# A change to a kernel

A Trainium2 kernel in raw Bass. Each change is traced through the code before it is run; then its result is given, and at the end why.

## The inputs

From the reference program:

~~~python
kernel_name = 'mk_adaln_ffn_d1_seqx_r2_c54201'
_drawn_inputs = setup_inputs
def setup_inputs(seed: int=0):
    np.random.seed(seed)
    _w = jnp.asarray
    def _rec_inputs():
        import jax
        import jax.numpy as jnp
        _rk = jax.random.key(seed)
        x = -0.000125 + 0.9999 * jax.random.normal(jax.random.fold_in(_rk, 1), (8, 512, 1024), jnp.float32)
        _lenS = 512 - jax.random.randint(jax.random.fold_in(_rk, 7), (8,), 0, max(1, 512 // 4) + 1, jnp.int32)
        _lenS2 = 512 - jax.random.randint(jax.random.fold_in(_rk, 8), (8,), 0, max(1, 512 // 4) + 1, jnp.int32)
        cond_2048 = 0.000782532 + 0.100527 * jax.random.normal(jax.random.fold_in(_rk, 11), (8, 1024), jnp.float32)
        return (x, cond_2048)
    x, cond_2048 = _rec_inputs()
    def _L0_cond_setup():
        import jax, jax.numpy as jnp
        import numpy as np
        key = jax.random.key(seed)
        k1, k2, k3 = jax.random.split(key, 3)
        B, L, D, K = (4, 2048, 1024, 4)
        x = jax.random.normal(k1, (B, L, D), dtype=jnp.float32)
        w = jax.random.normal(k2, (K, 1, D), dtype=jnp.float32) * 0.1
        b = jax.random.normal(k3, (D,), dtype=jnp.float32) * 0.1
        return {'x': x, 'w': w, 'b': b}
    _L0_cond_all = _L0_cond_setup()
    _L0_cond_in = {k: v for k, v in _L0_cond_all.items() if k in ('b',)}
    del _L0_cond_all
    def _L0_ffn_setup():
        import jax, jax.numpy as jnp
        import numpy as np
        B, S, H, E = (2, 2048, 1024, 8)
        key = jax.random.key(seed)
        k1, k2, k3 = jax.random.split(key, 3)
        x = jax.random.normal(k1, (B, S, H), dtype=jnp.float32)
        w_router = jax.random.normal(k2, (E, H), dtype=jnp.float32) * (1.0 / np.sqrt(H))
        w_experts = jax.random.normal(k3, (E, H, H), dtype=jnp.float32) * (1.0 / np.sqrt(H))
        return {'x': x, 'w_router': w_router, 'w_experts': w_experts}
    _L0_ffn_all = _L0_ffn_setup()
    _L0_ffn_in = {k: v for k, v in _L0_ffn_all.items() if k in ('w_router', 'w_experts')}
    del _L0_ffn_all
    return {'x': x, 'cond_2048': cond_2048, 'L0_cond_b': _L0_cond_in['b'], 'L0_ffn_w_router': _L0_ffn_in['w_router'], 'L0_ffn_w_experts': _L0_ffn_in['w_experts']}
def setup_inputs(seed=0):
    import zlib
    import numpy as np
    out = dict(_drawn_inputs(seed))
    spreads = {}
    factors = {}
    for name, (base, spread) in spreads.items():
        noise = np.random.default_rng([zlib.crc32(name.encode()), seed]).standard_normal(out[name].shape)
        drawn = base * np.exp(spread * noise) if base else spread * noise
        out[name] = jnp.asarray(drawn.astype(out[name].dtype))
    for name, factor in factors.items():
        out[name] = (out[name] * factor).astype(out[name].dtype)
    return out
~~~

## The kernel

This version passes the check below.

~~~python
from contextlib import ExitStack
import numpy as np
import concourse.bass as bass
from concourse import mybir
ALU = mybir.AluOpType
ACT = mybir.ActivationFunctionType
AX = mybir.AxisListType
F32 = mybir.dt.float32
F32R = mybir.dt.float32r
BF16 = mybir.dt.bfloat16
I32 = mybir.dt.int32
U32 = mybir.dt.uint32
P = 128
BATCH, SEQ, H, TAPS, EXPERTS = 8, 512, 1024, 8, 8
TOKENS = BATCH * SEQ
HC = H // P
TILES = TOKENS // P
PAD = TAPS - 1
HALF = 512
GROUP = 2
GROUPS = BATCH // GROUP
TPG = GROUP * SEQ // P
MOST_SLOTS = (TOKENS + EXPERTS * (P - 1)) // P
RING = 2
ROUNDS = -(-MOST_SLOTS // RING)
SLOTS = ROUNDS * RING + 1
HI, LO = 0, 1
WBUFS = 2
RAW = HC
W_SIZE = 2 * HC * H
PE_COUNT = [0, 0, 5, 5, 0, 0, 4, 4]
PE_TAPS = [list(range(n)) for n in PE_COUNT]
ACT_TAP = TAPS - 1
DVE_TAPS = [[k for k in range(TAPS) if k >= n and (n or k != ACT_TAP)] for n in PE_COUNT]
PE_CHUNKS = [c for c in range(HC) if PE_COUNT[c]]
N_PE = len(PE_CHUNKS)
assert N_PE % 2 == 0
DIAG = {ck: n for n, ck in enumerate((c, k) for c in range(HC) for k in PE_TAPS[c])}
LAG = 4
C_IDENT, C_BEFORE, C_ONES, C_IOTA = 0, P, 2 * P, 3 * P
C_FIRST = 4 * P
C_SLOT = C_FIRST + EXPERTS
C_TILE = C_SLOT + SLOTS
C_ROW = C_TILE + TILES
C_SPLIT = C_ROW + 1
C_CARRY = C_SPLIT + TILES
N_CONST = C_CARRY + EXPERTS * TILES
def shape_constants():
    c = np.zeros((P, N_CONST), np.float32)
    c[:, C_IDENT:C_IDENT + P] = np.eye(P)
    c[:, C_BEFORE:C_BEFORE + P] = np.triu(np.ones((P, P)), 1)
    c[:, C_ONES:C_ONES + P] = 1.0
    c[:, C_IOTA:C_IOTA + P] = np.arange(P)
    c[:, C_FIRST:C_FIRST + EXPERTS] = EXPERTS - np.arange(EXPERTS)
    c[:, C_SLOT:C_SLOT + SLOTS] = np.arange(SLOTS)
    c[:, C_TILE:C_TILE + TILES] = np.arange(TILES) + 1
    c[:, C_ROW] = np.arange(P)
    c[:, C_SPLIT:C_SPLIT + TILES] = P * np.arange(TILES)
    c[:, C_CARRY:C_CARRY + EXPERTS * TILES] = (np.arange(EXPERTS * TILES) % TILES > 0)
    return c
def dve_schedule():
    lanes = [[(c, k) for c in range(n, HC, 2) for k in DVE_TAPS[c]] for n in range(2)]
    order, last, done = [], {}, {}
    for n in range(max(map(len, lanes))):
        for lane in lanes:
            if n < len(lane):
                c, k = lane[n]
                order.append((c, k, last.get(c)))
                last[c] = len(order) - 1
                done[c] = len(order)
    return order, done
DVE_ORDER, DVE_DONE = dve_schedule()
DVE_PER_GROUP = len(DVE_ORDER)
def build(nc, x_t, x_rows, conv_w, conv_b, router, experts, consts, out):
    ctx = ExitStack()
    with ctx:
        def sb(name, shape, dt=F32):
            return ctx.enter_context(nc.sbuf_tensor(name, shape, dt))
        def sem(name):
            return ctx.enter_context(nc.semaphore(name))
        y_dram = nc.dram_tensor("y_dram", [TOKENS, H], F32, kind="Internal").ap()
        x_size, y_size = HC * GROUP * (PAD + SEQ), HC * GROUP * SEQ
        w_at = -(-nc.sbuf_base // 32) * 32
        w_all = sb("w_all", [P, max(WBUFS * W_SIZE, (WBUFS - 1) * W_SIZE + x_size + y_size)], F32R)
        assert nc.sbuf_base >= w_at + 4 * WBUFS * W_SIZE
        conv_at = w_at + 4 * (WBUFS - 1) * W_SIZE
        x_sb = nc.alloc_sbuf_tensor_at("x_sb", [P, HC, GROUP, PAD + SEQ], F32, offset=conv_at)
        y_t = nc.alloc_sbuf_tensor_at("y_t", [P, HC, GROUP, SEQ], F32, offset=conv_at + 4 * x_size)
        w_raw = sb("w_raw", [P, RAW, H])
        rows = sb("rows", [P, 2 * RING, H])
        y_row, x_row = rows[:, 0:RING, :], rows[:, RING:2 * RING, :]
        stage = [rows[:, 2 * n:2 * n + 2, :].rearrange("p a n -> p (a n)").rearrange("p (j n) -> p j n", j=TPG)
                 for n in range(2)]
        ys_at = -(-nc.sbuf_base // 32) * 32
        ys = sb("ys", [P, 2, RING, HC, P], F32R)
        assert len(DIAG) * P <= 2 * RING * HC * P and nc.sbuf_base >= ys_at + 4 * 2 * RING * HC * P
        diag = nc.alloc_sbuf_tensor_at("diag", [P, len(DIAG), P], F32, offset=ys_at)
        cst = sb("cst", [P, N_CONST])
        taps = sb("taps", [P, HC, TAPS])
        bias = sb("bias", [P, HC])
        wr = sb("wr", [P, HC, EXPERTS])
        logits = sb("logits", [P, TILES, EXPERTS])
        top = sb("top", [P, TILES])
        pick = sb("pick", [P, TILES, EXPERTS])
        place = sb("place", [P, EXPERTS, TILES])
        chosen = sb("chosen", [P, TILES, EXPERTS], BF16)
        before = sb("before", [P, 2 * P], BF16)
        scan = sb("scan", [P, EXPERTS, TILES])
        small = sb("small", [P, 6, EXPERTS])
        many = sb("many", [P, EXPERTS, TILES])
        pos = sb("pos", [P, TILES])
        pos_i = sb("pos_i", [P, 3, TILES], I32)
        slot_cmp = sb("slot_cmp", [P, SLOTS, EXPERTS])
        slot_f = sb("slot_f", [P, SLOTS])
        slot_expert = sb("slot_expert", [P, SLOTS], I32)
        slot_first = sb("slot_first", [P, SLOTS], I32)
        ids = sb("ids", [P, 4, SLOTS])
        ids_i = sb("ids_i", [P, SLOTS], I32)
        idx = sb("idx", [P, 2, RING], I32)
        last_round = sb("last_round", [P, 3], I32)
        full_rounds = sb("full_rounds", [P, 1], I32)
        w_sb = w_all[:, 0:WBUFS * W_SIZE]
        ident = cst[:, C_IDENT:C_IDENT + P]
        x_flat = x_sb[:, :, :, :].rearrange("p c b s -> p (c b s)")
        nA, nB = TILES * P // 2, TILES * SLOTS
        row_hot = x_flat[:, 0:nA].bitcast(BF16).rearrange("p (t r) -> p t r", t=TILES)
        slot_hot = x_flat[:, nA:nA + nB].bitcast(BF16).rearrange("p (t s) -> p t s", t=TILES)
        slot_eq = x_flat[:, nA + nB:nA + 2 * nB].rearrange("p (t s) -> p t s", t=TILES)
        ps = ctx.enter_context(nc.psum_tensor("ps", [P, 8, HALF], F32))
        conv_ps = [ps[:, 2 * n:2 * n + 2, :] for n in range(2)]
        logit_ps = ps[:, 4, 0:TILES * EXPERTS].rearrange("p (t e) -> p t e", t=TILES)
        rank_ps = ps[:, 0, 0:EXPERTS * TILES]
        total_ps = ps[:, 1, 0:EXPERTS * TILES]
        ids_ps = ps[:, 2, 0:2 * SLOTS]
        turn_ps = [ps[:, 6 + h, :] for h in range(2)]
        turn_both = ps[:, 6:8, :].rearrange("p a n -> p (a n)")
        out_ps = [ps[:, 2 * k:2 * k + 2, :].rearrange("p a n -> p (a n)") for k in range(RING)]
        taps_in = sem("taps_in")
        bias_in = sem("bias_in")
        const_in = sem("const_in")
        router_in = sem("router_in")
        before_ready = sem("before_ready")
        diag_ready = sem("diag_ready")
        pads_zero = sem("pads_zero")
        x_in = [sem(f"x_in{c}") for c in range(HC)]
        conv_mm = sem("conv_mm")
        conv_seed = sem("conv_seed")
        taps_done = sem("taps_done")
        turned = sem("turned")
        turn_copied = sem("turn_copied")
        logit_done = sem("logit_done")
        y_out = [sem(f"y_out{n}") for n in range(2)]
        route_step = sem("route_step")
        chosen_ready = sem("chosen_ready")
        ranked = sem("ranked")
        slot_known = sem("slot_known")
        hot_ready = sem("hot_ready")
        row_hot_ready = sem("row_hot_ready")
        ids_done = sem("ids_done")
        slots_ready = sem("slots_ready")
        ids_ready = sem("ids_ready")
        raw_in = [sem(f"raw_in{n}") for n in range(RAW)]
        w_hi = sem("w_hi")
        w_split = sem("w_split")
        idx_ready = sem("idx_ready")
        dma_allowed = sem("dma_allowed")
        y_got = [sem(f"y_got{n}") for n in range(RING)]
        x_got = [sem(f"x_got{n}") for n in range(RING)]
        ys_turned = sem("ys_turned")
        ys_hi = sem("ys_hi")
        ys_lo = sem("ys_lo")
        gemm_done = sem("gemm_done")
        res_done = sem("res_done")
        row_out = [sem(f"row_out{n}") for n in range(RING)]
        block = ctx.enter_context(nc.Block())
        HOT = 8
        LOW_SECOND = 4
        def pe_units(g, c):
            return g * N_PE + sum(m <= c for m in PE_CHUNKS)
        @block.sync
        def _(sp):
            def load_x(g, c):
                src = x_t[g, c] if isinstance(g, int) else x_t[bass.ds(g, 1), c].rearrange("g p b s -> (g p) b s")
                sp.dma_start(x_sb[:, c, :, PAD:], src).then_inc(x_in[c], 16)
            def load_raw(e, c, first):
                if not first:
                    sp.wait_ge(w_split, e * HC + (c + 1 - RAW))
                src = (experts[e, :, c, :] if isinstance(e, int)
                       else experts[bass.ds(e, 1), :, c, :].rearrange("e p f -> (e p) f"))
                sp.dma_start(w_raw[:, c % RAW, :], src).then_inc(raw_in[c % RAW], 16)
            def store_y(g, m):
                sp.wait_ge(turn_copied, (g * HC + 2 * m + 2) * 2)
                sp.dma_start(y_dram[bass.ds(g * (TPG * P), TPG * P), 2 * m * P:(2 * m + 2) * P]
                             .rearrange("(j p) n -> p j n", p=P), stage[m % 2]).then_inc(y_out[m % 2], 16)
            sp.dma_start(taps[:, :, :], conv_w).then_inc(taps_in, 16)
            load_x(0, 0)
            sp.dma_start(bias[:, :], conv_b).then_inc(bias_in, 16)
            load_x(0, 1)
            sp.dma_start(cst[:, :], consts).then_inc(const_in, 16)
            load_x(0, 2)
            sp.dma_start(wr[:, :, :], router).then_inc(router_in, 16)
            for c in range(3, HC):
                load_x(0, c)
            for c in range(HC):
                load_raw(0, c, True)
            with sp.Fori(0, GROUPS - 1) as g:
                for c in range(HC):
                    sp.wait_ge(taps_done, g * DVE_PER_GROUP + DVE_DONE[c])
                    load_x(g + 1, c)
                    if c % 2 == 1 and c > 2:
                        store_y(g, (c - 3) // 2)
                store_y(g, HC // 2 - 1)
            for m in range(HC // 2):
                store_y(GROUPS - 1, m)
            with sp.Fori(1, EXPERTS) as e:
                for c in range(HC):
                    load_raw(e, c, False)
        @block.scalar
        def _(act):
            act.wait_ge(taps_in, 16)
            act.wait_ge(bias_in, 16)
            act.wait_ge(pads_zero, 1)
            def seed(g, c, first):
                if not first:
                    act.wait_ge(logit_done, (g - 1) * HC + c + 1)
                if PE_COUNT[c]:
                    act.wait_ge(conv_mm, pe_units(g, c))
                    nc.scalar.activation(y_t[:, c, :, :], conv_ps[PE_CHUNKS.index(c) % 2], ACT.Identity,
                                         bias=bias[:, c:c + 1]).then_inc(conv_seed, 1)
                else:
                    act.wait_ge(x_in[c], (g + 1) * 16)
                    nc.scalar.activation(y_t[:, c, :, :], x_sb[:, c, :, ACT_TAP:ACT_TAP + SEQ], ACT.Identity,
                                         bias=bias[:, c:c + 1], scale=taps[:, c, ACT_TAP:ACT_TAP + 1]).then_inc(conv_seed, 1)
            def copy_out(g, c, first):
                for h in range(2):
                    act.wait_ge(turned, (g * HC + c) * 2 + h + 1)
                    if c % 2 == 0 and h == 0 and not (first and c < 4):
                        act.wait_ge(y_out[c // 2 % 2], g * 32 + c // 4 * 16)
                    nc.scalar.copy(stage[c // 2 % 2][:, 4 * h:4 * h + 4, c % 2 * P:(c % 2 + 1) * P],
                                   turn_ps[h].rearrange("p (j n) -> p j n", j=TPG // 2)).then_inc(turn_copied, 1)
            def high(e, buf, c):
                act.wait_ge(raw_in[c % RAW], (e * (HC // RAW) + (c // RAW + 1)) * 16)
                nc.scalar.copy(w_sb[:, bass.ds(buf * W_SIZE + c * H, H)], w_raw[:, c % RAW, :]).then_inc(w_hi, 1)
            for c in range(HC):
                seed(0, c, True)
                if c >= LAG:
                    copy_out(0, c - LAG, True)
            for c in range(HC):
                high(0, 0, c)
            with act.Fori(1, GROUPS) as g:
                for c in range(HC):
                    seed(g, c, False)
                    copy_out(g - (c < LAG), (c - LAG) % HC, False)
            for c in range(LAG, HC):
                copy_out(GROUPS - 1, c, False)
            act.wait_ge(ids_ready, 1)
            for c in range(HC):
                high(1, 1, c)
            act.wait_ge(slots_ready, 1)
            def slot(i, k, first):
                t = i * RING + k
                act.wait_ge(ys_turned, t + 1)
                if not first:
                    act.wait_ge(gemm_done, i * RING + (k + 1 - RING))
                nc.scalar.copy(ys[:, HI, k, :, :].rearrange("p c s -> p (c s)"), turn_both).then_inc(ys_hi, 1)
                if first and k == 0:
                    return
                new = act.value_load(slot_first[0:1, bass.ds(t - 1, 1)], min_val=0, max_val=1)
                with act.If(new == 1):
                    e = act.value_load(slot_expert[0:1, bass.ds(t - 1, 1)], min_val=1, max_val=EXPERTS - 2)
                    act.wait_ge(gemm_done, t - 1)
                    for c in range(HC):
                        high(e + 1, (e + 1) % WBUFS, c)
            for k in range(RING):
                slot(0, k, True)
            last = act.value_load(last_round[0:1, 2:3], min_val=0, max_val=ROUNDS - 1)
            with act.Fori(1, ROUNDS) as i:
                with act.If(i < last + 1):
                    for k in range(RING):
                        slot(i, k, False)
        @block.vector
        def _(dve):
            nc.vector.memset(x_sb[:, :, :, 0:PAD], 0.0).then_inc(pads_zero, 1)
            dve.wait_ge(taps_in, 16)
            dve.wait_ge(pads_zero, 1)
            with dve.Fori(0, GROUPS) as g:
                for c, k, before in DVE_ORDER:
                    if before is None:
                        dve.wait_ge(x_in[c], (g + 1) * 16)
                        dve.wait_ge(conv_seed, g * HC + c + 1)
                    else:
                        dve.wait_ge(taps_done, g * DVE_PER_GROUP + before + 1)
                    y = y_t[:, c, :, :]
                    nc.vector.scalar_tensor_tensor(out=y, in0=x_sb[:, c, :, k:k + SEQ], scalar=taps[:, c, k:k + 1],
                                                   in1=y, op0=ALU.mult, op1=ALU.add).then_inc(taps_done, 1)
            def low(e, buf, c):
                dve.wait_ge(w_hi, e * HC + c + 1)
                nc.vector.tensor_tensor(w_sb[:, bass.ds(buf * W_SIZE + (HC + c) * H, H)], w_raw[:, c % RAW, :],
                                        w_sb[:, bass.ds(buf * W_SIZE + c * H, H)].bitcast(F32), ALU.subtract
                                        ).then_inc(w_split, 1)
            steps = [0]
            def step(ins):
                steps[0] += 1
                ins.then_inc(route_step, 1)
                dve.wait_ge(route_step, steps[0])
            def per_token(a):
                return a.unsqueeze(2).to_broadcast([P, TILES, EXPERTS])
            def per_tile(a):
                return a.unsqueeze(1).to_broadcast([P, TILES, EXPERTS])
            dve.wait_ge(logit_done, GROUPS * HC)
            step(nc.vector.tensor_copy(logits[:, :, :], logit_ps))
            step(nc.vector.tensor_reduce(top[:, :], logits[:, :, :], AX.X, ALU.max))
            step(nc.vector.tensor_tensor(pick[:, :, :], logits[:, :, :], per_token(top[:, :]), ALU.is_equal))
            step(nc.vector.tensor_tensor(pick[:, :, :], pick[:, :, :], per_tile(cst[:, C_FIRST:C_FIRST + EXPERTS]), ALU.mult))
            step(nc.vector.tensor_reduce(top[:, :], pick[:, :, :], AX.X, ALU.max))
            step(nc.vector.tensor_scalar(top[:, :], top[:, :], 1.0, None, ALU.max))
            nc.vector.tensor_tensor(chosen[:, :, :], per_token(top[:, :]), per_tile(cst[:, C_FIRST:C_FIRST + EXPERTS]),
                                    ALU.is_equal).then_inc(chosen_ready, 1)
            dve.wait_ge(ranked, 1)
            flat = scan[:, :, :].rearrange("p e t -> p (e t)")
            step(nc.vector.tensor_tensor_scan(flat, cst[:, C_CARRY:C_CARRY + EXPERTS * TILES], total_ps, 0.0, ALU.mult, ALU.add))
            step(nc.vector.tensor_tensor(many[:, :, :], scan[:, :, TILES - 1].unsqueeze(2).to_broadcast([P, EXPERTS, TILES]),
                                         cst[:, C_SPLIT:C_SPLIT + TILES].unsqueeze(1).to_broadcast([P, EXPERTS, TILES]),
                                         ALU.is_gt))
            step(nc.vector.tensor_reduce(small[:, 2, :], many[:, :, :], AX.X, ALU.add))
            step(nc.vector.tensor_scalar(small[:, 2, :], small[:, 2, :], 1.0, None, ALU.max))
            end, start = small[:, 0, :], small[:, 3, :]
            step(nc.vector.tensor_tensor_scan(end, cst[:, C_ONES:C_ONES + EXPERTS], small[:, 2, :], 0.0, ALU.mult, ALU.add))
            step(nc.vector.tensor_tensor(start, end, small[:, 2, :], ALU.subtract))
            step(nc.vector.scalar_tensor_tensor(out=place[:, :, :], in0=start.unsqueeze(2).to_broadcast([P, EXPERTS, TILES]),
                                                scalar=float(P), in1=scan[:, :, :], op0=ALU.mult, op1=ALU.add))
            step(nc.vector.tensor_tensor(place[:, :, :].rearrange("p e t -> p (e t)"), rank_ps,
                                         place[:, :, :].rearrange("p e t -> p (e t)"), ALU.add))
            step(nc.vector.tensor_tensor(pick[:, :, :], place[:, :, :].rearrange("p e t -> p t e"), chosen[:, :, :], ALU.mult))
            step(nc.vector.tensor_reduce(pos[:, :], pick[:, :, :], AX.X, ALU.add))
            step(nc.vector.tensor_copy(pos_i[:, 0, :], pos[:, :]))
            step(nc.vector.tensor_scalar(pos_i[:, 1, :], pos_i[:, 0, :], P - 1, None, ALU.bitwise_and))
            step(nc.vector.tensor_scalar(pos_i[:, 2, :], pos_i[:, 0, :], 7, None, ALU.logical_shift_right))
            nc.vector.tensor_tensor(slot_eq, pos_i[:, 2, :].unsqueeze(2).to_broadcast([P, TILES, SLOTS]),
                                    cst[:, C_SLOT:C_SLOT + SLOTS].unsqueeze(1).to_broadcast([P, TILES, SLOTS]),
                                    ALU.is_equal).then_inc(slot_known, 1)
            dve.wait_ge(slot_known, 1)
            nc.vector.tensor_scalar(slot_hot[:, :, 0:SLOTS], slot_eq, cst[:, C_ROW:C_ROW + 1], None, ALU.mult
                                    ).then_inc(hot_ready, 1)
            for t in range(0, TILES, HOT):
                nc.vector.tensor_tensor(row_hot[:, t:t + HOT, :], pos_i[:, 1, t:t + HOT].unsqueeze(2).to_broadcast([P, HOT, P]),
                                        cst[:, C_IOTA:C_IOTA + P].unsqueeze(1).to_broadcast([P, HOT, P]), ALU.is_equal
                                        ).then_inc(row_hot_ready, 1)
            dve.wait_ge(ids_done, 1)
            step(nc.vector.tensor_copy(ids[:, 0:2, :].rearrange("p a s -> p (a s)"), ids_ps))
            step(nc.vector.tensor_scalar(ids[:, 2, :], ids[:, 1, :], 0.5, float(2 * TOKENS), ALU.is_lt, ALU.mult))
            step(nc.vector.scalar_tensor_tensor(out=ids[:, 3, :], in0=ids[:, 1, :], scalar=float(P), in1=ids[:, 0, :],
                                                op0=ALU.mult, op1=ALU.add))
            nc.vector.scalar_tensor_tensor(out=ids_i[:, :], in0=ids[:, 3, :], scalar=float(-P), in1=ids[:, 2, :],
                                           op0=ALU.add, op1=ALU.add).then_inc(ids_ready, 1)
            def per_slot(a, n):
                return a.unsqueeze(1).to_broadcast([P, SLOTS, n])
            def slots(n):
                return cst[:, C_SLOT:C_SLOT + SLOTS].unsqueeze(2).to_broadcast([P, SLOTS, n])
            step(nc.vector.tensor_tensor(slot_cmp[:, :, :], slots(EXPERTS), per_slot(end, EXPERTS), ALU.is_ge))
            step(nc.vector.tensor_reduce(slot_f[:, :], slot_cmp[:, :, :], AX.X, ALU.add))
            step(nc.vector.tensor_scalar(slot_expert[:, :], slot_f[:, :], float(EXPERTS - 1), None, ALU.min))
            step(nc.vector.tensor_tensor(slot_cmp[:, :, 0:EXPERTS - 2], slots(EXPERTS - 2),
                                         per_slot(start[:, 1:EXPERTS - 1], EXPERTS - 2), ALU.is_equal))
            step(nc.vector.tensor_reduce(slot_f[:, :], slot_cmp[:, :, 0:EXPERTS - 2], AX.X, ALU.add))
            step(nc.vector.tensor_copy(slot_first[:, :], slot_f[:, :]))
            step(nc.vector.tensor_copy(last_round[:, 0:1], end[:, EXPERTS - 1:EXPERTS]))
            step(nc.vector.tensor_scalar(last_round[:, 1:2], last_round[:, 0:1], -1.0, None, ALU.add))
            step(nc.vector.tensor_scalar(full_rounds[:, :], last_round[:, 0:1], RING.bit_length() - 1, None,
                                         ALU.logical_shift_right))
            nc.vector.tensor_scalar(last_round[:, 2:3], last_round[:, 1:2], RING.bit_length() - 1, None, ALU.logical_shift_right
                                    ).then_inc(slots_ready, 1)
            for c in range(LOW_SECOND):
                low(1, 1, c)
            dve.wait_ge(slots_ready, 1)
            def residual(i, k):
                dve.wait_ge(gemm_done, i * RING + k + 1)
                dve.wait_ge(x_got[k], (i + 1) * 16)
                nc.vector.tensor_tensor(x_row[:, k, :], out_ps[k], x_row[:, k, :], ALU.add).then_inc(res_done, 1)
            def slot(i, k, first):
                t = i * RING + k
                dve.wait_ge(ys_hi, t + 1)
                nc.vector.tensor_tensor(ys[:, LO, k, :, :].rearrange("p c s -> p (c s)"), turn_both,
                                        ys[:, HI, k, :, :].rearrange("p c s -> p (c s)").bitcast(F32), ALU.subtract
                                        ).then_inc(ys_lo, 1)
                if first and k == 0:
                    for c in range(LOW_SECOND, HC):
                        low(1, 1, c)
                    return
                if not first:
                    residual(i - 1, k)
                new = dve.value_load(slot_first[0:1, bass.ds(t - 1, 1)], min_val=0, max_val=1)
                with dve.If(new == 1):
                    e = dve.value_load(slot_expert[0:1, bass.ds(t - 1, 1)], min_val=1, max_val=EXPERTS - 2)
                    for c in range(HC):
                        low(e + 1, (e + 1) % WBUFS, c)
            for k in range(RING):
                slot(0, k, True)
            last = dve.value_load(last_round[0:1, 2:3], min_val=0, max_val=ROUNDS - 1)
            full = dve.value_load(full_rounds[0:1, 0:1], min_val=0, max_val=ROUNDS)
            with dve.Fori(1, ROUNDS) as i:
                with dve.If(i < last + 1):
                    for k in range(RING):
                        slot(i, k, False)
            residual(last, 0)
            with dve.If(last < full):
                residual(last, 1)
        @block.tensor
        def _(pe):
            pe.wait_ge(const_in, 16)
            pe.wait_ge(router_in, 16)
            pe.wait_ge(pads_zero, 1)
            def conv(g, c, first):
                n = PE_CHUNKS.index(c)
                if first:
                    pe.wait_ge(diag_ready, 1 + DIAG[c, PE_TAPS[c][-1]])
                pe.wait_ge(x_in[c], (g + 1) * 16)
                if not (first and n < 2):
                    back = PE_CHUNKS[n - 2 if n >= 2 else N_PE - 1 - (N_PE - 1 - n) % 2]
                    pe.wait_ge(conv_seed, (g if n >= 2 else g - 1) * HC + back + 1)
                for b in range(GROUP):
                    for k in PE_TAPS[c]:
                        mm = nc.tensor.matmul(conv_ps[n % 2][:, b, :], diag[:, DIAG[c, k], :], x_sb[:, c, b, k:k + SEQ],
                                              start=(k == PE_TAPS[c][0]), stop=(k == PE_TAPS[c][-1]))
                mm.then_inc(conv_mm, 1)
            def add_logits(g, c):
                pe.wait_ge(taps_done, g * DVE_PER_GROUP + DVE_DONE[c])
                y = y_t[:, c, :, :].rearrange("p b s -> p (b s)")
                for j in range(TPG):
                    mm = nc.tensor.matmul(ps[:, 4, bass.ds((g * TPG + j) * EXPERTS, EXPERTS)], y[:, j * P:(j + 1) * P],
                                          wr[:, c, :], start=(c == 0 and j == 0), stop=(c == HC - 1 and j == TPG - 1),
                                          skip_group_check=True)
                mm.then_inc(logit_done, 1)
            def turn_y(g, c, first):
                y = y_t[:, c, :, :].rearrange("p b s -> p (b s)")
                for h in range(2):
                    if not (first and c == 0):
                        pe.wait_ge(turn_copied, (g * HC + c) * 2 + h - 1)
                    for q in range(TPG // 2):
                        j = h * (TPG // 2) + q
                        tr = nc.tensor.transpose(turn_ps[h][:, q * P:(q + 1) * P], y[:, j * P:(j + 1) * P], ident)
                    tr.then_inc(turned, 1)
            for c in range(HC):
                if PE_COUNT[c]:
                    conv(0, c, True)
                if c >= LAG:
                    add_logits(0, c - LAG)
                    turn_y(0, c - LAG, True)
            with pe.Fori(1, GROUPS) as g:
                for c in range(HC):
                    if PE_COUNT[c]:
                        conv(g, c, False)
                    add_logits(g - (c < LAG), (c - LAG) % HC)
                    turn_y(g - (c < LAG), (c - LAG) % HC, False)
            for c in range(LAG, HC):
                add_logits(GROUPS - 1, c)
            for c in range(LAG, HC - 1):
                turn_y(GROUPS - 1, c, False)
            pe.wait_ge(chosen_ready, 1)
            hot = chosen[:, :, :].rearrange("p t e -> p e t")
            pe.wait_ge(before_ready, 2)
            nc.tensor.matmul(total_ps, before[:, P:], hot, start=True, stop=True)
            nc.tensor.matmul(rank_ps, before[:, 0:P], hot, start=True, stop=True).then_inc(ranked, 1)
            turn_y(GROUPS - 1, HC - 1, False)
            pe.wait_ge(hot_ready, 2)
            for t in range(TILES):
                if t % HOT == 0:
                    pe.wait_ge(row_hot_ready, t // HOT + 1)
                mm = nc.tensor.matmul(ids_ps, row_hot[:, t, :], slot_hot[:, t, :], start=(t == 0), stop=(t == TILES - 1))
            mm.then_inc(ids_done, 1)
            def turn(i, k, first):
                pe.wait_ge(y_got[k], (i + 1) * 16)
                if not first:
                    pe.wait_ge(ys_lo, i * RING + k)
                for c in range(HC):
                    tr = nc.tensor.transpose(turn_ps[c // 4][:, c % 4 * P:(c % 4 + 1) * P],
                                             y_row[:, k, c * P:(c + 1) * P], ident)
                tr.then_inc(ys_turned, 1)
            def gemm(i, k, first):
                e = pe.value_load(slot_expert[0:1, bass.ds(i * RING + k, 1)], min_val=0, max_val=EXPERTS - 1)
                pe.wait_ge(ys_lo, i * RING + k + 1)
                pe.wait_ge(w_split, (e + 1) * HC)
                if not first:
                    pe.wait_ge(res_done, i * RING + (k + 1 - RING))
                at = (e % WBUFS) * W_SIZE
                for c in range(HC):
                    for a, b in ((HI, HI), (HI, LO), (LO, HI)):
                        for f in range(2):
                            mm = nc.tensor.matmul(out_ps[k][:, f * HALF:(f + 1) * HALF], ys[:, a, k, c, :],
                                                  w_sb[:, bass.ds(at + ((b * HC + c) * H + f * HALF), HALF)],
                                                  start=(c == 0 and (a, b) == (HI, HI)),
                                                  stop=(c == HC - 1 and (a, b) == (LO, HI)))
                mm.then_inc(gemm_done, 1)
            pe.wait_ge(slots_ready, 1)
            turn(0, 0, True)
            for k in range(RING):
                turn((k + 1) // RING, (k + 1) % RING, False)
                gemm(0, k, True)
            last = pe.value_load(last_round[0:1, 2:3], min_val=0, max_val=ROUNDS - 1)
            full = pe.value_load(full_rounds[0:1, 0:1], min_val=0, max_val=ROUNDS)
            with pe.Fori(1, ROUNDS) as i:
                with pe.If(i < last + 1):
                    turn(i, 1, False)
                    gemm(i, 0, False)
                    with pe.If(i < full):
                        turn(i + 1, 0, False)
                        gemm(i, 1, False)
        @block.gpsimd
        def _(pool):
            last_token = pool.alloc_register("last_token")
            pool.wait_ge(const_in, 16)
            pool.wait_ge(taps_in, 16)
            for (c, k), n in DIAG.items():
                nc.gpsimd.tensor_scalar(diag[:, n, :], ident, taps[:, c, k:k + 1], None, ALU.mult).then_inc(diag_ready, 1)
            nc.gpsimd.tensor_tensor(before[:, 0:P], cst[:, C_BEFORE:C_BEFORE + P], cst[:, C_ONES:C_ONES + P], ALU.subtract
                                    ).then_inc(before_ready, 1)
            nc.gpsimd.tensor_copy(before[:, P:], cst[:, C_ONES:C_ONES + P]).then_inc(before_ready, 1)
            for c in range(HC):
                pool.wait_ge(w_hi, c + 1)
                nc.gpsimd.tensor_tensor(w_sb[:, (HC + c) * H:(HC + c + 1) * H], w_raw[:, c, :],
                                        w_sb[:, c * H:(c + 1) * H].bitcast(F32), ALU.subtract).then_inc(w_split, 1)
            pool.wait_ge(slot_known, 1)
            nc.gpsimd.tensor_tensor(slot_hot[:, :, SLOTS:], slot_eq,
                                    cst[:, C_TILE:C_TILE + TILES].unsqueeze(2).to_broadcast([P, TILES, SLOTS]),
                                    ALU.mult).then_inc(hot_ready, 1)
            def look_up(n, t, k, nth):
                nc.gpsimd.tensor_copy(idx[:, n, k:k + 1], ids_i[:, bass.ds(t, 1)]).then_inc(idx_ready, 1)
                pool.wait_ge(idx_ready, nth)
                pool.sem_inc(dma_allowed, 1)
                return bass.IndirectOffsetOnAxis(ap=idx[:, n, k:k + 1].bitcast(U32), axis=0)
            def gather_y(i, k, first):
                t = i * RING + k
                if not first:
                    pool.wait_ge(ys_turned, t + (1 - RING))
                    pool.sem_inc(dma_allowed, 1)
                nth = t + 1 + (t - 1) if not (first and k == 0) else 1
                at = look_up(0, t, k, nth)
                nc.gpsimd.indirect_dma_start(y_row[:, k, :], None, y_dram, at, bounds_check=last_token,
                                             oob_is_err=False).then_inc(y_got[k], 16)
            def gather_x(i, k, first):
                t = i * RING + k
                if not first:
                    pool.wait_ge(row_out[k], i * 16)
                    pool.sem_inc(dma_allowed, 1)
                at = look_up(1, t, k, (t + 2) + (t + 1))
                nc.gpsimd.indirect_dma_start(x_row[:, k, :], None, x_rows, at, bounds_check=last_token,
                                             oob_is_err=False).then_inc(x_got[k], 16)
            def scatter(i, k):
                pool.wait_ge(res_done, i * RING + k + 1)
                pool.sem_inc(dma_allowed, 1)
                at = bass.IndirectOffsetOnAxis(ap=idx[:, 1, k:k + 1].bitcast(U32), axis=0)
                nc.gpsimd.indirect_dma_start(out, at, x_row[:, k, :], None, bounds_check=last_token,
                                             oob_is_err=False).then_inc(row_out[k], 16)
            pool.reg_mov(last_token, TOKENS - 1)
            for n in range(2):
                pool.wait_ge(y_out[n], 16 * GROUPS * HC // 4)
            pool.wait_ge(ids_ready, 1)
            gather_y(0, 0, True)
            gather_y(0, 1, True)
            gather_x(0, 0, True)
            gather_y(1, 0, False)
            gather_x(0, 1, True)
            pool.wait_ge(slots_ready, 1)
            last = pool.value_load(last_round[0:1, 2:3], min_val=0, max_val=ROUNDS - 1)
            full = pool.value_load(full_rounds[0:1, 0:1], min_val=0, max_val=ROUNDS)
            with pool.Fori(1, ROUNDS) as i:
                with pool.If(i < last + 1):
                    for k in range(RING):
                        gather_y(i + (k + 1) // RING, (k + 1) % RING, False)
                        scatter(i - 1, k)
                        gather_x(i, k, False)
            scatter(last, 0)
            with pool.If(last < full):
                scatter(last, 1)
            pool.wait_ge(row_out[0], (last + 1) * 16)
            pool.wait_ge(row_out[1], full * 16)
def kernel(x, cond_2048, L0_cond_b, L0_ffn_w_router, L0_ffn_w_experts):
    import numpy as _np
    import concourse.bacc as _bacc
    from concourse import mybir as _mybir
    from concourse.bass_utils import run_bass_kernel_spmd as _run
    x = _np.asarray(x)
    arrays = {
        "x_t": x.reshape(GROUPS, GROUP, SEQ, HC, P).transpose(0, 3, 4, 1, 2),
        "x_rows": x.reshape(TOKENS, H),
        "conv_w": _np.asarray(cond_2048).reshape(TAPS, HC, P).transpose(2, 1, 0),
        "conv_b": _np.asarray(L0_cond_b).reshape(HC, P).transpose(1, 0),
        "router": _np.asarray(L0_ffn_w_router).reshape(EXPERTS, HC, P).transpose(2, 1, 0),
        "experts": _np.asarray(L0_ffn_w_experts).reshape(EXPERTS, H, HC, P).transpose(0, 3, 2, 1),
        "consts": shape_constants(),
    }
    arrays = {k: _np.ascontiguousarray(v) for k, v in arrays.items()}
    nc = _bacc.Bacc("TRN2", target_bir_lowering=False, num_devices=1)
    args = [nc.dram_tensor(k, v.shape, _mybir.dt.from_np(v.dtype), kind="ExternalInput").ap() for k, v in arrays.items()]
    out = nc.dram_tensor("out", (TOKENS, H), _mybir.dt.float32, kind="ExternalOutput").ap()
    build(nc, *args, out)
    r = _run(nc, [arrays], core_ids=[0])
    return r.results[0]["out"].reshape(BATCH, SEQ, H)
~~~

## The check

Each version is built for the chip and then run in the instruction-level simulator with its race detector on. The run must end, and the outputs must be finite and agree with the reference within bounds. A version can fail by a data race, a semaphore race, a deadlock, NaN or inf, wrong values, a read of memory that it has not written, or a refusal by the build. The simulator fills memory that was never written with NaN and refuses most reads of bytes that still belong to an earlier tile.

## Change 1, to the kernel above

~~~diff
--- before.py
+++ after.py
@@ -174,7 +174,7 @@
         row_out = [sem(f"row_out{n}") for n in range(RING)]
         block = ctx.enter_context(nc.Block())
         HOT = 8
-        LOW_SECOND = 4
+        LOW_FIRST = 4
         def pe_units(g, c):
             return g * N_PE + sum(m <= c for m in PE_CHUNKS)
         @block.sync
@@ -245,12 +245,12 @@
                 seed(0, c, True)
                 if c >= LAG:
                     copy_out(0, c - LAG, True)
-            for c in range(HC):
-                high(0, 0, c)
             with act.Fori(1, GROUPS) as g:
                 for c in range(HC):
                     seed(g, c, False)
                     copy_out(g - (c < LAG), (c - LAG) % HC, False)
+            for c in range(HC):
+                high(0, 0, c)
             for c in range(LAG, HC):
                 copy_out(GROUPS - 1, c, False)
             act.wait_ge(ids_ready, 1)
@@ -298,6 +298,8 @@
                 nc.vector.tensor_tensor(w_sb[:, bass.ds(buf * W_SIZE + (HC + c) * H, H)], w_raw[:, c % RAW, :],
                                         w_sb[:, bass.ds(buf * W_SIZE + c * H, H)].bitcast(F32), ALU.subtract
                                         ).then_inc(w_split, 1)
+            for c in range(LOW_FIRST):
+                low(0, 0, c)
             steps = [0]
             def step(ins):
                 steps[0] += 1
@@ -346,6 +348,7 @@
                 nc.vector.tensor_tensor(row_hot[:, t:t + HOT, :], pos_i[:, 1, t:t + HOT].unsqueeze(2).to_broadcast([P, HOT, P]),
                                         cst[:, C_IOTA:C_IOTA + P].unsqueeze(1).to_broadcast([P, HOT, P]), ALU.is_equal
                                         ).then_inc(row_hot_ready, 1)
+            low(0, 0, LOW_FIRST)
             dve.wait_ge(ids_done, 1)
             step(nc.vector.tensor_copy(ids[:, 0:2, :].rearrange("p a s -> p (a s)"), ids_ps))
             step(nc.vector.tensor_scalar(ids[:, 2, :], ids[:, 1, :], 0.5, float(2 * TOKENS), ALU.is_lt, ALU.mult))
@@ -370,8 +373,7 @@
                                          ALU.logical_shift_right))
             nc.vector.tensor_scalar(last_round[:, 2:3], last_round[:, 1:2], RING.bit_length() - 1, None, ALU.logical_shift_right
                                     ).then_inc(slots_ready, 1)
-            for c in range(LOW_SECOND):
-                low(1, 1, c)
+            low(0, 0, LOW_FIRST + 1)
             dve.wait_ge(slots_ready, 1)
             def residual(i, k):
                 dve.wait_ge(gemm_done, i * RING + k + 1)
@@ -384,7 +386,9 @@
                                         ys[:, HI, k, :, :].rearrange("p c s -> p (c s)").bitcast(F32), ALU.subtract
                                         ).then_inc(ys_lo, 1)
                 if first and k == 0:
-                    for c in range(LOW_SECOND, HC):
+                    for c in range(LOW_FIRST + 2, HC):
+                        low(0, 0, c)
+                    for c in range(HC):
                         low(1, 1, c)
                     return
                 if not first:
@@ -479,11 +483,14 @@
             def gemm(i, k, first):
                 e = pe.value_load(slot_expert[0:1, bass.ds(i * RING + k, 1)], min_val=0, max_val=EXPERTS - 1)
                 pe.wait_ge(ys_lo, i * RING + k + 1)
-                pe.wait_ge(w_split, (e + 1) * HC)
+                if not (first and k == 0):
+                    pe.wait_ge(w_split, (e + 1) * HC)
                 if not first:
                     pe.wait_ge(res_done, i * RING + (k + 1 - RING))
                 at = (e % WBUFS) * W_SIZE
                 for c in range(HC):
+                    if first and k == 0:
+                        pe.wait_ge(w_split, c + 1)
                     for a, b in ((HI, HI), (HI, LO), (LO, HI)):
                         for f in range(2):
                             mm = nc.tensor.matmul(out_ps[k][:, f * HALF:(f + 1) * HALF], ys[:, a, k, c, :],
@@ -515,10 +522,6 @@
             nc.gpsimd.tensor_tensor(before[:, 0:P], cst[:, C_BEFORE:C_BEFORE + P], cst[:, C_ONES:C_ONES + P], ALU.subtract
                                     ).then_inc(before_ready, 1)
             nc.gpsimd.tensor_copy(before[:, P:], cst[:, C_ONES:C_ONES + P]).then_inc(before_ready, 1)
-            for c in range(HC):
-                pool.wait_ge(w_hi, c + 1)
-                nc.gpsimd.tensor_tensor(w_sb[:, (HC + c) * H:(HC + c + 1) * H], w_raw[:, c, :],
-                                        w_sb[:, c * H:(c + 1) * H].bitcast(F32), ALU.subtract).then_inc(w_split, 1)
             pool.wait_ge(slot_known, 1)
             nc.gpsimd.tensor_tensor(slot_hot[:, :, SLOTS:], slot_eq,
                                     cst[:, C_TILE:C_TILE + TILES].unsqueeze(2).to_broadcast([P, TILES, SLOTS]),
~~~

### Trace

1. Hunks in diff order.
 - `LOW_SECOND` becomes `LOW_FIRST = 4`.
 - Scalar: `high(0, 0, c)` moves from before to after the `act.Fori(1, GROUPS)` loop; it touches `w_raw`, weight buffer 0 HI, `raw_in`, `w_hi`.
 - Vector: `low(0, 0, 0..3)` follows the convolution loop; it touches buffer 0 LO, `w_hi`, `w_split`.
 - Vector: `low(0, 0, 4)` follows the `row_hot` loop.
 - Vector: `low(1, 1, 0..3)` after `slots_ready` is replaced by `low(0, 0, 5)`.
 - Vector, `slot(0, 0, True)`: `low(0, 0, 6..7)`, then `low(1, 1, 0..7)`, after the `ys_lo` increment.
 - PE: `gemm(0, 0, True)` waits `w_split >= c + 1` per chunk instead of 8 at once.
 - Pool: the eight subtractions that wrote buffer 0 LO, with their `w_hi` waits and `w_split` increments, are removed.

2. Names: `LOW_SECOND` had two uses, `range(LOW_SECOND)` and `range(LOW_SECOND, HC)`, and both are replaced. No stale name is left. The new Vector ops use the same `tensor_tensor` form as `low(1, 1, c)`, with SBUF operands starting at partition 0, so both inputs start in one quadrant. No new allocation is made.

3. Does the moved `high(0, 0, c)` overwrite live convolution data? `W_SIZE` = 2*8*1024 = 16384 floats. Buffer 0 is floats 0..16383 of `w_all`; `x_sb` starts at `conv_at = w_at + 4 * W_SIZE`. Buffer 0 is disjoint from `x_sb`, `y_t` and the hot matrices. `raw_in[c]` reaches 16 from the loads issued before the sync loop, so `high(0, 0, c)` waits only for 16. Closed.

4. Can the move stall the end of the convolution? DVE waits `w_hi >= 1..4` after its `Fori`. Scalar reaches `high(0, 0, 0)` after `seed(3, 7)` and `copy_out(3, 3)`. Those need `conv_mm`, `logit_done`, and `turned`, all from PE loop iterations up to g = 3 whose DVE work is in the finished or running DVE loop. `copy_out(3, 4..7)` comes afterwards; PE's `turn_y(3, 4..6)` waits on `turn_copied`, which scalar provides after the eight `high`s. The highs wait on nothing from PE or DVE. DVE's `logit_done >= 32` comes from `add_logits`, placed before those turns. No cycle here.

5. Count of `w_split` over the changed code. With the Pool loop gone, DVE is the only incrementer:
 - after convolution, `low(0, 0, 0..3)`: 4;
 - after `row_hot`, `low(0, 0, 4)`: 5;
 - after the `slots_ready` increment, `low(0, 0, 5)`: 6;
 - within `slot(0, 0, True)`, after `dve.wait_ge(ys_hi, t + 1)` with t = 0, `low(0, 0, 6)` and `low(0, 0, 7)`: 7, 8.
 So w_split stays at 6 until `ys_hi` is 1.

6. Who writes the raw ring next? In `load_raw(e, c, False)`, sync waits `w_split >= e * HC + (c + 1 - RAW)`. With RAW = 8 and e = 1 this is c + 1. Chunks 0..5 need 1..6 and are issued. Chunk 6 needs 7, chunk 7 needs 8. Sync is therefore held at `load_raw(1, 6)` until `low(0, 0, 6)` completes.

7. Who increments `ys_hi`? Only scalar's `slot`, in the `nc.scalar.copy(ys[:, HI, k, ...], turn_both).then_inc(ys_hi, 1)`. Scalar's program order after `high(0, 0, 0..7)` is: `copy_out(3, 4..7)`, `act.wait_ge(ids_ready, 1)`, `high(1, 1, 0..7)`, `act.wait_ge(slots_ready, 1)`, then `slot(0, 0, True)`. The diff leaves that part alone.
 `high(1, 1, 6)` waits `raw_in[6] >= (1 * (8 // 8) + (6 // 8 + 1)) * 16` = 32. `raw_in[6]` stands at 16 from expert 0, and the second 16 comes only from `load_raw(1, 6)`.

8. Is there a way round? The chain is:
 - DVE at `ys_hi >= 1`, ahead of `low(0, 0, 6)`;
 - scalar at `raw_in[6] >= 32`, ahead of the `ys_hi` copy;
 - sync at `w_split >= 7`, ahead of the `raw_in[6]` load.
 Each wait is met only by an instruction behind the next one. Other sources: Pool no longer touches `w_split`; its only part of this code is `gather_y`/`gather_x`, on other semaphores. PE increments none of the three. The scalar stream is sequential, with a strict FIFO queue according to the Trainium skill's ScalarE/VectorE description in "PSUM — Partial Sum Buffer", so the later copy cannot pass the wait. The cycle is closed for every input and timing. The old Pool loop brought `w_split` to 8 without reference to `ys_hi`, and those increments are exactly what this cycle lacks.

9. Does anything else fail before that point? `slot_hot` and `row_hot` lie at `x_sb` floats up to 2048 + 2*32*41 = 4672, inside 8304. `high(1, 1, c)` covers floats 0..8191 of that region and waits `ids_ready`, which follows `ids_done`, thus PE's last read of the hot matrices. The `y_t` reads by `turn_y(3, 7)` lie above 8304, clear of those writes. `low(1, 1, c)` is never reached.

10. Is reloading `w_raw` safe? `load_raw(1, 0..5)` waits on the completion of `low(0, 0, c)`, which itself waits `w_hi >= c + 1`, so both readers of chunk c are finished. `w_split` has one incrementing engine, giving thresholds a definite meaning. No race shows.

11. PE's per-chunk wait: does slot 0 use expert 0? `small[:, 2, :]` is clamped to at least 1, so `end[0] >= 1` and slot 0 gives expert 0, buffer 0. The waits c + 1 = 1..8 cover chunk c's HI and LO. PE would stop earlier anyway, at `turn(0, 1, False)`, which waits `ys_lo >= 1`; DVE cannot supply it, being held at `ys_hi`.

12. Weighing: nothing found races or misreads before the first slot. The certain fault is the three-engine cycle of steps 6 to 8, with `w_split` fixed at 6 and `raw_in[6]` at 16. The expected result is that the run never ends and is reported as a deadlock.

Verdict before the run: it deadlocks (chance of passing: 2 in 100).

### Result

The version deadlocked.

~~~text
DeadlockException: Deadlock detected!
simulate(): machine quiescent with 35 timeline(s) still parked — deadlock:
  core 0 I-1147: parked on SemWait { wait: SyncWait { sync_type: semaphore, id: 149, ant_name: Some("ys_hi"), wait_mode: sem_ge_imm, wait_value: Some(1), wait_reg: None }, receive_overhead_ns: 7 }
  core 0 I-2405: parked on SemWait { wait: SyncWait { sync_type: semaphore, id: 150, ant_name: Some("ys_lo"), wait_mode: sem_ge_imm, wait_value: Some(1), wait_reg: None }, receive_overhead_ns: 29 }
[cut]
~~~

## Trying a fix

Steps 6 to 8 found it. I-1147, parked on `ys_hi` at 1, fits the vector wait; I-2405 on `ys_lo` at 1 is likely step 11's PE wait. The cut hides the rest. `low(0, 0, 6)` and `low(0, 0, 7)` must precede the `ys_hi` wait.

~~~diff
--- before.py
+++ after.py
@@ -374,5 +374,6 @@
             nc.vector.tensor_scalar(last_round[:, 2:3], last_round[:, 1:2], RING.bit_length() - 1, None, ALU.logical_shift_right
                                     ).then_inc(slots_ready, 1)
-            low(0, 0, LOW_FIRST + 1)
+            for c in range(LOW_FIRST + 1, HC):
+                low(0, 0, c)
             dve.wait_ge(slots_ready, 1)
             def residual(i, k):
@@ -387,6 +388,4 @@
                                         ).then_inc(ys_lo, 1)
                 if first and k == 0:
-                    for c in range(LOW_FIRST + 2, HC):
-                        low(0, 0, c)
                     for c in range(HC):
                         low(1, 1, c)
~~~

All eight expert 0 subtractions now need only `w_hi` up to 8, supplied before scalar reaches `high(1, 1, 0)`. `w_split` reaches 8, both held raw loads issue, and scalar can reach the `ys_hi` copy. The counts and their order stay unchanged, with the vector engine as sole incrementer. The remaining risk is a race hidden behind the deadlock in the per-chunk PE waits or the moved highs; the counts and buffer ranges give none, so a pass is expected. Chance of passing: 93 in 100.

The patched version passed the check.

The pass confirms that the cycle is gone in the simulator, and the patched version was not run on a chip. The patch cures the fault. It gives up the overlap of chunks 6 and 7 with slot 0: `w_split` is 8 before the first `ys_lo`, so the per-chunk waits in `gemm` no longer hold PE. Scalar's `high(1, 1, 6)` and `high(1, 1, 7)` could instead follow its first `ys_hi` copy, so the "must precede" of the try is too strong. The printed lines name only the waits on `ys_hi` and `ys_lo`. The waits of scalar on `raw_in[6]` and of sync on `w_split` are read from the code, and the pass bears them out.

## Why change 1 failed

The rule comes from the code: the last read that frees a ring slot must not stand behind a wait whose signal needs that slot's refill. Before the change, the removed Pool loop brought `w_split` to 8 independently of `ys_hi`. A chip would hang too (not run), since the Trainium skill's "Debugging Trainium Hangs" names unsatisfiable semaphore waits as a cause.

The trace in hindsight. The forecast before the run was right, and steps 6 to 8 decided it. Step 11 also predicted a `ys_lo >= 1` wait, which the message prints. Recounted: SLOTS 41, hot matrices with `slot_eq` to float 4672 (`row_hot` and `slot_hot` alone end at 3360), `x_sb` 8304 and `W_SIZE` 16384 all hold. One detail of step 4 is false: `turn_y(3, 4)` waits `turn_copied` at 55 and 56, which `copy_out(3, 3)` reaches before the eight `high`s; of the three turns it names, only `turn_y(3, 5)` and `turn_y(3, 6)` need copies made after them. Its conclusion of no cycle there stands, and the patched version passed with the moved `high(0, 0, c)` in place.

To carry over. When a ring slot's last reader moves behind a later wait, recount the semaphore value reached before that wait and follow the refill it gates to every engine whose next step needs that refill.
